# Group-normalised sign convolution, binary weights from samples, scaled and added to input

A Trainium2 kernel in raw Bass, and a series of changes to it. Each change is traced through the code, then its result is given.

The kernel normalises each image by group statistics, takes signs, convolves them with 3x3 sign weights, scales the sums by `alpha_sb` and adds the input held in `x_sb`. It first builds the weights over `LOADS` weight loads, and all five engines take part. It then walks the images in triples through `bodies`, which traces a first body, a hardware loop and a last body. The sync engine moves images, the scalar engine computes sums and signs, gpsimd the variances, the tensor engine the products, and the vector engine the statistics and outputs. Each engine runs its own instruction stream, and only counted semaphores such as `signs_done`, `low_done` and `out_done` order one engine or transfer against another.

## The inputs

The reference program's inputs, by name, type and shape:

~~~text
x: float32 [64, 256, 28, 28]
L0_conv_M: float32 [256, 256, 3, 3]
L0_conv_Z: float32 [8, 256, 256, 3, 3]
L0_conv_alpha: float32 [256, 1, 1]
L0_conv_rv: float32 [1, 8]
~~~

## The kernel

This version passes the check below. Parts that the changes do not touch are left out, as marked.

~~~python
from contextlib import ExitStack
import concourse.bass as bass
from concourse import mybir
P = 128
ALU = mybir.AluOpType
ACT = mybir.ActivationFunctionType
BF16 = mybir.dt.bfloat16
F32 = mybir.dt.float32
F32R = mybir.dt.float32r
I32 = mybir.dt.int32
I16 = mybir.dt.int16
U16 = mybir.dt.uint16
GROUPS = 32
GN_EPS = 1e-5
Z_SCALE = 100.0
PACK = 4095
FRACTION = 65536.0
TRI = 3
BODY = 4
TOP_ROWS = 17
SPLIT = 14
STAT_LEAD = 2
OWN_SLOTS = 4
ZR = 3
MR = 2
QR = 4
ACT_DRAWS = 3
def conv_preact(nc, x, M, Z, alpha, rv, out):
    N, C, H, W = x.shape
    K, CO, CI, KH, KW = Z.shape
    HALVES = C // P
    assert H == W and HALVES == 2 and CO == C and CI == C and KH == 3 and KW == 3
    TRIPLES = N // TRI
    BODIES = TRIPLES // BODY
    assert N % TRI == 1 and TRIPLES % BODY == 1 and BODIES > 3 and BODY % 2 == 0
    assert SPLIT * P < PACK / 2 and 9 * C - SPLIT * P < PACK / 2 and 9 * C * (PACK + 1) < 2 ** 24
    PIX = H * W
    HALF_PIX = PIX // 2
    PITCH = W + 1
    SPAN = H * PITCH
    TILES = TRI + 2
    TOP_PIX = TOP_ROWS * PITCH - 1
    MIDDLE = TOP_ROWS * PITCH
    REST = SPAN - 1 - MIDDLE
    HALF_SPAN = SPAN // 2
    SIDE_PIX = (REST // 2 + 1, REST // 2 - 1)
    assert REST % 4 == 2 and HALF_SPAN % PITCH == 0 and TOP_PIX % 2 == 0 and TRI * SIDE_PIX[0] <= 512 and TOP_PIX <= 512
    SLOTS = TRI * BODY
    SIGNS = (H + 2) * PITCH + 2
    TAPS = KH * KW
    CB = 32
    CW = CB * TAPS
    UNITS = HALVES * CI // CB
    LOADS = UNITS // 2
    PARTS = P // CB
    GROUP_UNITS = UNITS // HALVES
    CPG = C // GROUPS
    BLOCK = 32
    assert BLOCK % CPG == 0 and TRI * 4 <= BLOCK
    BUILD_AT = GROUP_UNITS // 2
    TAP_ROUNDS = 3
    QUAD = 32
    ROW_ORDER = (1, 0, 2)
    KQ = P // QUAD
    assert K // KQ == 2 and TAPS == 9
    CONST_STEPS = 2 * 4 + 3 + 1 + 1 + KQ
    DONE_EARLY = UNITS - 2
    PRODUCTS = HALVES * TAPS
    Z_FLOATS = ZR * K * 2 * CW
    X_FLOATS = max(SLOTS * HALVES * PIX, OWN_SLOTS * HALVES * PIX + Z_FLOATS)
# ... lines 71 to 75 left out
    with ExitStack() as ctx:
        def sb(name, shape, dt):
            return ctx.enter_context(nc.sbuf_tensor(name, shape, dt))
        def psum(name, shape, dt):
            return ctx.enter_context(nc.psum_tensor(name, shape, dt))
        def sem(name):
            return ctx.enter_context(nc.semaphore(name))
# ... lines 83 to 89 left out
        low = sb("low", [P, 2, TRI, SPAN], F32)
        rv_sb = sb("rv_sb", [P, K], F32)
        alpha_sb = sb("alpha_sb", [P, HALVES], F32)
        ident = sb("ident", [P, 3, P], BF16)
        one = sb("one", [P, P], F32)
# ... lines 95 to 108 left out
        shift = sb("shift", [P, BODY, TRI, 2], F32)
        x_sb = x_flat[:, 0:SLOTS * HALVES * PIX].rearrange("p (s h f) -> p s h f", h=HALVES, f=PIX)
        z_sb = x_flat[:, OWN_SLOTS * HALVES * PIX:OWN_SLOTS * HALVES * PIX + Z_FLOATS].rearrange(
            "p (r q j f) -> p r q j f", r=ZR, q=K // KQ, j=KQ)
        z_sq = whole[:].bitcast(F32).rearrange("p r t f -> p (r t f)")[:, 0:2 * K * CW].rearrange(
            "p (k f) -> p k f", k=K)
        low_flat = low[:].rearrange("p r t f -> p (r t f)")
        inv = low_flat[:, 0:QR * CW].rearrange("p (r f) -> p r f", r=QR)
        w = low_flat[:, QR * CW:2 * QR * CW].rearrange("p (r f) -> p r f", r=QR)
        w_sign = low_flat[:, 2 * QR * CW:2 * QR * CW + HALVES * PARTS * CW].bitcast(BF16).rearrange(
            "p (c h f) -> p c h f", c=HALVES, h=HALVES)
        conv_ps = [psum(f"conv_ps{i}", [P, 512], F32) for i in range(TILES)]
        wt_ps = [psum(f"wt_ps{i}", [P, 512], F32) for i in range(3)]
        q_ps = [conv_ps[2], conv_ps[3], conv_ps[4], wt_ps[0]]
        a_ps = wt_ps[1:3]
        taps_ps = [conv_ps[1], conv_ps[1], conv_ps[1], conv_ps[2], conv_ps[3], wt_ps[1]]
        rv_loaded = sem("rv_loaded")
        alpha_loaded = sem("alpha_loaded")
        part_loaded = [[sem(f"part_loaded{p}_{i}") for i in range(ZR)] for p in range(K // KQ)]
        x_loaded = [sem(f"x_loaded{i}") for i in range(SLOTS)]
        stored = [sem(f"stored{i}") for i in range(SLOTS)]
        const_step = sem("const_step")
        borders_zero = sem("borders_zero")
        mix_step = sem("mix_step")
        z_squares_done = sem("z_squares_done")
        dve_squares_done = sem("dve_squares_done")
        m_squares_done = sem("m_squares_done")
        q_done = sem("q_done")
        a_first_done = sem("a_first_done")
        a_done = sem("a_done")
# ... lines 139 to 162 left out
        def loaded(c, p):
            return part_loaded[p][c % ZR], 16 * (KQ + 1 - p) * (c // ZR + 1)
        def part_number(c, p, u=0):
            return 2 * c + p + 1 + (u if c == LOADS - 1 and p == 1 else 0)
        ALONE = (0, 1, 5)
        def alone(n):
            return len([i for i in ALONE if i < n]) if isinstance(n, int) else len(ALONE)
        def need(eng, s, value):
            if not (isinstance(value, int) and value <= 0):
                eng.wait_ge(s, value)
        def bodies(eng, body):
            body(0, BODY, True, False)
            with eng.Fori(1, BODIES - 1, 1) as r:
                body(r, BODY, False, False)
            body(BODIES - 1, BODY, False, True)
        def width(t, last):
            return 1 if last and t == BODY + 1 else 0 if last and t > BODY + 1 else TRI
        def slot_of(t, j):
            return (TRI * t + j) % SLOTS
        def laps(t, j):
            return (TRI * t + j) // SLOTS
        def columns(b):
            return TOP_PIX if b < TRI else TRI * SIDE_PIX[b - TRI] if b < TILES else HALF_SPAN
        END, ONE = BODY, BODY + 1
        FIRST = tuple(TILES + i for i in range(2 * TRI))
        LAST = tuple((END, b) for b in FIRST) + ((ONE, TILES), (ONE, TILES + 1))
        BEFORE = (TRIPLES - 1) * TRI * HALVES
        def first_tile(k):
            return 0 if isinstance(k, int) and k <= 0 else k * TILES + 1
        LAST_TILE = first_tile(TRIPLES - 1)
        def bank(b):
            return (b + 1) % TILES
        def tile_ahead(t, i, first):
            return FIRST[-1 - i] if first and t == 1 else TILES - 1 - i
        def flat_tile(v, b):
            return v if b < TRI or b >= TILES else v.rearrange("p (j f) -> p j f", j=TRI)
        def image_tile(v, b, skip=0, drop=0):
            if b < TRI:
                return v[:, b, skip:TOP_PIX - drop]
            if b >= TILES:
                j, half = divmod(b - TILES, 2)
                return v[:, j, half * HALF_SPAN + skip:(half + 1) * HALF_SPAN - drop]
            start = MIDDLE + (0, SIDE_PIX[0])[b - TRI]
            return v[:, :, start + skip:start + SIDE_PIX[b - TRI] - drop]
        def sums_of_tile(b, at, skip, drop):
            if b < TRI or b >= TILES:
                return conv_ps[at][:, skip:columns(b) - drop]
            v = conv_ps[at][:, 0:columns(b)].rearrange("p (j f) -> p j f", j=TRI)
            return v[:, :, skip:SIDE_PIX[b - TRI] - drop]
        block = ctx.enter_context(nc.Block())
        @block.sync
        def _(sp):
            def load_weights(c):
                b, h = divmod(c, HALVES)
                need(sp, q_done, 2 * (c - ZR + 1))
                need(sp, z_squares_done, 2 * (c - ZR + 1))
                need(sp, dve_squares_done, 2 * (c - ZR + 1))
                need(sp, m_squares_done, c - ZR + 1)
                cols = slice(b * 2 * CW, (b + 1) * 2 * CW)
                for kq in range(K // KQ):
                    for j in range(KQ):
                        sp.dma_start(z_sb[:, c % ZR, kq, j], z_v[kq, h, :, :, j, cols]
                                     ).then_inc(part_loaded[kq][c % ZR], 16)
                    if kq == 0:
                        sp.dma_start(m_sb[:, c % ZR], m_v[h * P:(h + 1) * P, cols]
                                     ).then_inc(part_loaded[kq][c % ZR], 16)
            def load(r, t, j, first):
                if not (first and laps(t, j) == 0):
                    sp.wait_ge(stored[slot_of(t, j)], (r + laps(t, j)) * 16)
                sp.dma_start(x_sb[:, slot_of(t, j)], x_v[r * SLOTS + TRI * t + j]).then_inc(x_loaded[slot_of(t, j)], 16)
            def store(r, t, j):
                sp.wait_ge(out_done, (r * SLOTS + TRI * t + j + 1) * HALVES)
                sp.dma_start(out_v[r * SLOTS + TRI * t + j], x_sb[:, slot_of(t, j)]).then_inc(stored[slot_of(t, j)], 16)
            for c in range(LOADS):
                load_weights(c)
                if c == 1:
                    load(0, 0, 0, True)
            for i in range(1, SLOTS):
                if i == OWN_SLOTS:
                    sp.wait_ge(q_done, UNITS)
                    sp.wait_ge(z_squares_done, part_number(LOADS - 1, 1, 1))
                    sp.wait_ge(dve_squares_done, part_number(LOADS - 1, 1, 1))
                load(0, i // TRI, i % TRI, True)
            def body(r, count, first, last):
                for t in range(count):
                    store(r, t, 0)
                    store(r, t, 1)
                    if width(t + BODY, last) > 0:
                        load(r, t + BODY, 0, first)
                    store(r, t, 2)
                    for j in range(1, width(t + BODY, last)):
                        load(r, t + BODY, j, first)
            bodies(sp, body)
            def store_rows(t, j, r0, r1):
                n = (BODIES - 1) * SLOTS + TRI * t + j
                sp.dma_start(out_v[n][:, :, r0 * W:r1 * W],
                             x_sb[:, slot_of(t, j), :, r0 * W:r1 * W]).then_inc(stored[slot_of(t, j)], 16)
            for j in range(TRI):
                sp.wait_ge(out_done, BEFORE + (j + 1) * HALVES)
                store_rows(END, j, 0, H)
            sp.wait_ge(rows_done, HALVES)
            store_rows(ONE, 0, 0, H // 2)
            sp.wait_ge(out_done, N * HALVES)
            store_rows(ONE, 0, H // 2, H)
            for n in range(SLOTS):
                sp.wait_ge(stored[n], 16 * (len(range(n, N, SLOTS)) + (1 if n == slot_of(ONE, 0) else 0)))
        @block.tensor
        def _(pe):
            def q_sums(c, p):
# ... lines 272 to 322 left out
            def products(t, b, at, n0, n1):
# ... lines 324 to 334 left out
                return mm
            def first_products(t, b, at, images, number, begun=0):
                need(pe, low_done, number - TILES + 1)
                if begun < TAPS:
                    pe.wait_ge(signs_done, images * HALVES - 1)
                    products(t, b, at, begun, TAPS)
                pe.wait_ge(signs_done, images * HALVES)
                products(t, b, at, TAPS, SPLIT).then_inc(first_done, 1)
            def rest_products(t, b, at, number):
                pe.wait_ge(part_done, number + 1)
                products(t, b, at, SPLIT, PRODUCTS).then_inc(rest_done, 1)
# ... lines 346 to 363 left out
            pe.wait_ge(w_sign_done, UNITS)
            for n in range(TAP_ROUNDS, HALVES * TAP_ROUNDS):
                pack(n, 1)
            products(0, FIRST[1], 1, 0, TAPS)
            def first_triple():
                pe.wait_ge(act_wts_done, 3)
                first_products(0, FIRST[0], 0, 1, 0, TAPS)
                first_products(0, FIRST[1], 1, 1, 1, TAPS)
                pe.wait_ge(act_wts_done, 4)
                rest_products(0, FIRST[0], 0, 0)
                rest_products(0, FIRST[1], 1, 1)
                for i in range(2, 2 * TRI):
                    first_products(0, FIRST[i], i % TILES, i // 2 + 1, i)
                    if i > 2:
                        rest_products(0, FIRST[i - 1], (i - 1) % TILES, i - 1)
            def body(r, count, first, last):
                for t in range(count):
                    k = r * BODY + t
                    if first and t == 0:
                        first_triple()
                        continue
                    for b in range(TILES):
                        number = first_tile(k) + b
                        first_products(t, b, bank(b), k * TRI + min(b + 1, TRI), number)
                        if b == 0:
                            rest_products(t - 1, tile_ahead(t, 0, first), bank(TILES - 1), number - 1)
                        else:
                            rest_products(t, b - 1, bank(b - 1), number - 1)
            bodies(pe, body)
            for i, (t, b) in enumerate(LAST):
                images = N if t == ONE else N - TRI + (b - TILES) // 2
                first_products(t, b, bank(i), images, LAST_TILE + i)
                t, b = LAST[i - 1] if i > 0 else (END - 1, TILES - 1)
                rest_products(t, b, bank(i - 1), LAST_TILE + i - 1)
            rest_products(ONE, TILES + 1, bank(len(LAST) - 1), LAST_TILE + len(LAST) - 1)
        @block.scalar
        def _(act):
            act.dma_start(rv_sb[:], rv.to_broadcast([P, K])).then_inc(rv_loaded, 16)
            for h in range(HALVES):
                act.dma_start(alpha_sb[:, h:h + 1], alpha_v[h]).then_inc(alpha_loaded, 16)
            def part_squares(c, p, c0=0, c1=2 * CW):
                act.wait_ge(*loaded(c, p))
                if p == 0:
                    need(act, a_first_done, c)
                else:
                    need(act, a_done, 2 * c)
                nc.scalar.activation(z_sq[:, p * KQ:p * KQ + ACT_DRAWS, c0:c1], z_sb[:, c % ZR, p, 0:ACT_DRAWS, c0:c1],
                                     ACT.Square).then_inc(z_squares_done, 1)
            def unit_inv(c):
                act.wait_ge(a_full, c + 1)
                need(act, w_done, c - QR + 1)
                nc.scalar.activation(inv[:, c % QR], m_sq[:, c // 2 % MR, c % 2 * CW:(c % 2 + 1) * CW],
                                     ACT.Abs_reciprocal_sqrt).then_inc(inv_done, 1)
            def unit_sign(c):
                act.wait_ge(w_done, c + 1)
                b, h = divmod(c // 2, HALVES)
                ch, slot = divmod(b * 2 + c % 2, PARTS)
                nc.scalar.activation(w_sign[:, ch, h, slot * CW:(slot + 1) * CW], w[:, c % QR],
                                     ACT.Sign).then_inc(w_sign_done, 1)
            def copy_taps(n):
                ch, g = divmod(n, TAP_ROUNDS)
                act.wait_ge(taps_done, n + 1)
                nt = TAPS // TAP_ROUNDS
                g = ROW_ORDER[g]
                nc.scalar.activation(wts[:, ch, g * nt:(g + 1) * nt].rearrange("p t o -> p (t o)"),
                                     taps_ps[n][:, 0:nt * P], ACT.Copy).then_inc(act_wts_done, 1)
            def sums(r, t, j, block=None):
                block = t % BODY if block is None else block
                act.wait_ge(x_loaded[slot_of(t, j)], (r + laps(t, j) + 1) * 16)
                n = r * SLOTS + TRI * t + j
                need(act, act_sums_done, (n - alone(n)) * 2)
                x0 = x_sb[:, slot_of(t, j), 0]
                nc.scalar.activation(unread[:, 0], x0, ACT.Copy, scale=1.0 / PIX,
                                     accum_out=chan[:, block, j, 0:1]).then_inc(act_sums_done, 1)
                nc.scalar.activation(unread[:, 1], x0, ACT.Square, scale=1.0 / W,
                                     accum_out=chan[:, block, j, 1:2]).then_inc(act_sums_done, 1)
            def deviation(g, t, j0, j1):
                act.wait_ge(var_done, g + 1)
                nc.scalar.activation(rstd[:, t % BODY, j0:j1], var_eps[:, t % BODY, j0:j1],
                                     ACT.Abs_reciprocal_sqrt).then_inc(rstd_done, 1)
            def half_signs(k, g, t, j, h):
                act.wait_ge(shift_done, g + 1)
                need(act, rest_done, first_tile(k - 1))
                o = signs[:, t % 2 * TRI + j, h, PITCH:(H + 1) * PITCH].rearrange(
                    "p (a b) -> p a b", b=PITCH)[:, :, 1:W + 1]
                nc.scalar.activation(o, x_sb[:, slot_of(t, j), h].rearrange("p (a b) -> p a b", b=W), ACT.Sign,
                                     bias=shift[:, t % BODY, j, h:h + 1],
                                     scale=rstd[:, t % BODY, j, h:h + 1]).then_inc(signs_done, 1)
            def image_signs(k, g, t, j):
                for h in range(HALVES):
                    half_signs(k, g, t, j, h)
            def fraction(b, at, number):
                act.wait_ge(first_done, number + 1)
                need(act, whole_done, number - TILES + 1)
                nc.scalar.activation(part[:, at, 0:columns(b)], conv_ps[at][:, 0:columns(b)], ACT.Copy,
                                     scale=-FRACTION / PACK, bias=FRACTION / 2).then_inc(part_done, 1)
            for c in range(LOADS - 1):
                part_squares(c, 0)
                if c >= 1:
                    unit_inv(2 * c - 2)
                    unit_inv(2 * c - 1)
                if c == BUILD_AT + 2:
                    copy_taps(1)
                part_squares(c, 1)
                if c >= 1:
                    unit_sign(2 * c - 2)
                    unit_sign(2 * c - 1)
                if c == LOADS - 4:
                    deviation(0, 0, 0, 1)
                    act.wait_ge(borders_zero, 3)
                if c == LOADS - 3:
                    half_signs(0, 0, 0, 0, 0)
                if c == LOADS - 2:
                    half_signs(0, 0, 0, 0, 1)
            part_squares(LOADS - 1, 0)
            unit_inv(UNITS - 4)
            unit_inv(UNITS - 3)
            part_squares(LOADS - 1, 1, 0, CW)
            part_squares(LOADS - 1, 1, CW, 2 * CW)
            unit_sign(UNITS - 4)
            unit_inv(UNITS - 2)
            unit_sign(UNITS - 3)
            unit_inv(UNITS - 1)
            unit_sign(UNITS - 2)
            unit_sign(UNITS - 1)
            for n in range(TAP_ROUNDS, HALVES * TAP_ROUNDS):
                copy_taps(n)
            def first_triple():
                sums(0, 0, 2, BODY - 1)
                fraction(FIRST[0], 0, 0)
                deviation(1, 0, 1, 2)
                fraction(FIRST[1], 1, 1)
                image_signs(0, 1, 0, 1)
                deviation(2, 0, 2, TRI)
                image_signs(0, 2, 0, 2)
                fraction(FIRST[2], 2, 2)
                sums(0, 1, 0)
                fraction(FIRST[3], 3, 3)
                sums(0, 1, 1)
                fraction(FIRST[4], 4, 4)
                deviation(TRI, 1, 0, TRI)
                image_signs(1, TRI, 1, 0)
                fraction(FIRST[5], 0, 5)
                image_signs(1, TRI, 1, 1)
                image_signs(1, TRI, 1, 2)
            def second_triple():
                fraction(0, bank(0), first_tile(1))
                sums(0, 2, 0)
                sums(0, 2, 1)
                fraction(1, bank(1), first_tile(1) + 1)
                sums(0, 2, 2)
                fraction(2, bank(2), first_tile(1) + 2)
                sums(0, 3, 0)
                deviation(TRI + 1, 2, 0, TRI)
                image_signs(2, TRI + 1, 2, 0)
# ... lines 519 to 521 left out
                image_signs(2, TRI + 1, 2, 2)
                sums(0, 3, 1)
                sums(0, 3, 2)
            def body(r, count, first, last):
                for t in range(count):
                    k = r * BODY + t
                    if first and t == 0:
                        first_triple()
                        continue
                    if first and t == 1:
                        second_triple()
                        continue
                    later, then = width(t + STAT_LEAD, last), width(t + 1, last)
                    late = first and t == 2
                    for b in range(TILES):
                        if b < later and not late:
                            sums(r, t + STAT_LEAD, b)
                        fraction(b, bank(b), first_tile(k) + b)
                        if b < later and late:
                            sums(r, t + STAT_LEAD, b)
                        if b == (2 if late else 1):
                            deviation(k + 3, t + 1, 0, then)
                        if 2 <= b < 2 + then:
                            image_signs(k + 1, k + 3, t + 1, b - 2)
            bodies(act, body)
            for i, (t, b) in enumerate(LAST):
                fraction(b, bank(i), LAST_TILE + i)
                if i == 1:
                    deviation(TRIPLES + 2, ONE, 0, 1)
                if i == 2:
                    image_signs(TRIPLES, TRIPLES + 2, ONE, 0)
        @block.gpsimd
        def _(pool):
            made = [0]
            def after(ins):
                made[0] += 1
                ins.then_inc(const_step, 1)
                pool.wait_ge(const_step, made[0])
            after(nc.gpsimd.memset(select[:], 0.0))
            for k in range(KQ):
                after(nc.gpsimd.affine_select(out=select[:, k], in_=select[:, k], compare_op=ALU.not_equal, fill=1.0,
                                              base=-k, pattern=[[-KQ, QUAD]], channel_multiplier=1))
            after(nc.gpsimd.memset(one[:], 0.0))
            after(nc.gpsimd.affine_select(out=one[:], in_=one[:], compare_op=ALU.not_equal, fill=1.0, base=0,
                                          pattern=[[-1, P]], channel_multiplier=1))
            after(nc.gpsimd.memset(hundredth[:], 1.0 / Z_SCALE))
            after(nc.gpsimd.affine_select(out=hundredth[:], in_=hundredth[:], compare_op=ALU.is_ge, fill=0.0, base=0,
                                          pattern=[[-KQ, QUAD]], channel_multiplier=1))
            after(nc.gpsimd.affine_select(out=hundredth[:], in_=hundredth[:], compare_op=ALU.is_ge, fill=0.0,
                                          base=KQ - 1, pattern=[[KQ, QUAD]], channel_multiplier=-1))
            for k, value in enumerate((1.0, PACK + 1.0, -1.0)):
                after(nc.gpsimd.memset(ident[:, k], 0.0))
                after(nc.gpsimd.affine_select(out=ident[:, k], in_=ident[:, k], compare_op=ALU.not_equal, fill=value,
                                              base=0, pattern=[[-1, P]], channel_multiplier=1))
            after(nc.gpsimd.memset(chan[:], 0.0))
            border = signs[:].bitcast(F32).rearrange("p s h f -> p (s h) f")
            rows = border[:, :, PITCH:(H + 1) * PITCH].rearrange("p n (a b) -> p n a b", b=PITCH)
            nc.gpsimd.memset(border[:, :, 0:PITCH], 0.0).then_inc(borders_zero, 1)
            nc.gpsimd.memset(rows[:, :, :, 0:1], 0.0).then_inc(borders_zero, 1)
            nc.gpsimd.memset(border[:, :, (H + 1) * PITCH:SIGNS], 0.0).then_inc(borders_zero, 1)
            def variance(g, t, j0, j1, spot=None):
                pool.wait_ge(grp_done, g + 1)
                v = slice(j0, j1)
                spot = t % BODY if spot is None else spot
                mean = grp[:, spot, v, 0:4:2]
                nc.gpsimd.tensor_tensor(mean_sq[:, t % BODY, v], mean, mean, ALU.mult).then_inc(var_step, 1)
                pool.wait_ge(var_step, g * 2 + 1)
                nc.gpsimd.tensor_tensor(var[:, t % BODY, v], grp[:, spot, v, 1:4:2], mean_sq[:, t % BODY, v],
                                        ALU.subtract).then_inc(var_step, 1)
            for i in range(TRI):
                variance(i, 0, i, i + 1, BODY + i)
            def body(r, count, first, last):
                for t in range(count):
                    if width(t + 1, last) > 0:
                        variance(r * BODY + t + 3, t + 1, 0, width(t + 1, last))
            bodies(pool, body)
            variance(TRIPLES + 2, ONE, 0, 1)
        @block.vector
        def _(dve):
            dve.wait_ge(rv_loaded, 16)
            dve.wait_ge(const_step, 1 + KQ)
            for kq in range(K // KQ):
                nc.vector.tensor_scalar(mix[:, kq], select[:, 0], rv_sb[:, kq * KQ:kq * KQ + 1], None,
                                        ALU.mult).then_inc(mix_step, 1)
            for k in range(1, KQ):
                for kq in range(K // KQ):
                    dve.wait_ge(mix_step, (k - 1) * (K // KQ) + kq + 1)
                    nc.vector.scalar_tensor_tensor(out=mix[:, kq], in0=select[:, k],
                                                   scalar=rv_sb[:, kq * KQ + k:kq * KQ + k + 1], in1=mix[:, kq],
                                                   op0=ALU.mult, op1=ALU.add).then_inc(mix_step, 1)
            def part_squares(c, p, c0=0, c1=2 * CW):
                dve.wait_ge(*loaded(c, p))
                if p == 0:
                    need(dve, a_first_done, c)
                else:
                    need(dve, a_done, 2 * c)
                z = z_sb[:, c % ZR, p, ACT_DRAWS:KQ, c0:c1]
                nc.vector.tensor_tensor(z_sq[:, p * KQ + ACT_DRAWS:(p + 1) * KQ, c0:c1], z, z,
                                        ALU.mult).then_inc(dve_squares_done, 1)
            def m_squares(c):
                need(dve, inv_done, 2 * (c - MR + 1))
                nc.vector.tensor_tensor(m_sq[:, c % MR], m_sb[:, c % ZR], m_sb[:, c % ZR],
                                        ALU.mult).then_inc(m_squares_done, 1)
            def unit_a_sum(c):
                dve.wait_ge(a_done, c + 1)
                dve.wait_ge(m_squares_done, c // 2 + 1)
                m = m_sq[:, c // 2 % MR, c % 2 * CW:(c % 2 + 1) * CW]
                nc.vector.tensor_tensor(m, a_ps[c % 2][:, 0:CW], m, ALU.add).then_inc(a_full, 1)
            def unit_w(c):
                dve.wait_ge(inv_done, c + 1)
                dve.wait_ge(q_done, c + 1)
                need(dve, w_sign_done, c - QR + 1)
                nc.vector.tensor_tensor(w[:, c % QR], q_ps[c % 4][:, 0:CW], inv[:, c % QR],
                                        ALU.mult).then_inc(w_done, 1)
            def copy_taps(n):
                ch, g = divmod(n, TAP_ROUNDS)
                dve.wait_ge(taps_done, n + 1)
                nt = TAPS // TAP_ROUNDS
                g = ROW_ORDER[g]
                nc.vector.tensor_copy(wts[:, ch, g * nt:(g + 1) * nt].rearrange("p t o -> p (t o)"),
                                      taps_ps[n][:, 0:nt * P]).then_inc(dve_wts_done, 1)
            def steps(n):
                return alone(n) * 6 + (n - alone(n)) * 3
            def stats_of_both(i, q0, q1):
                dve.wait_ge(x_loaded[i], 16)
                for q in range(q0, q1):
                    h, a = divmod(q, 2)
                    nc.vector.bn_stats(bn[:, i % TRI, q],
                                       x_sb[:, i, h, a * HALF_PIX:(a + 1) * HALF_PIX]).then_inc(bn_step, 1)
# ... lines 651 to 663 left out
            def half_stats(r, t, j):
                dve.wait_ge(x_loaded[slot_of(t, j)], (r + laps(t, j) + 1) * 16)
                for a in range(2):
                    nc.vector.bn_stats(bn[:, j, a], x_sb[:, slot_of(t, j), 1, a * HALF_PIX:(a + 1) * HALF_PIX]
                                       ).then_inc(bn_step, 1)
                dve.wait_ge(bn_step, steps(r * SLOTS + TRI * t + j) + 2)
            def half_sums(r, t, j, block=None):
                c = chan[:, t % BODY if block is None else block, j]
                n = steps(r * SLOTS + TRI * t + j)
                nc.vector.bn_aggr(c[:, 2:4], bn[:, j, 0:2].rearrange("p c k -> p (c k)")).then_inc(bn_step, 1)
                dve.wait_ge(bn_step, n + 3)
                nc.vector.scalar_tensor_tensor(out=c[:, 3:4], in0=c[:, 2:3], scalar=c[:, 2:3], in1=c[:, 3:4],
                                               op0=ALU.mult, op1=ALU.add).then_inc(dve_sums_done, 1)
            def sums(r, t, j, between):
                half_stats(r, t, j)
                between()
                half_sums(r, t, j)
            def bounded(g, t, j0, j1):
                dve.wait_ge(var_step, (g + 1) * 2)
                nc.vector.tensor_scalar(var_eps[:, t % BODY, j0:j1], var[:, t % BODY, j0:j1], 0.0, GN_EPS, ALU.max,
                                        ALU.add).then_inc(var_done, 1)
            def group_turn(g, t, images, block=None):
                need(dve, act_sums_done, (images - alone(images)) * 2)
                dve.wait_ge(dve_sums_done, images)
                nc.vector.transpose(by_value[:, t % 2], chan[:, t % BODY if block is None else block].rearrange("p j k -> p (j k)")
                                    ).then_inc(grp_step, 1)
            def group_add(g, t):
                dve.wait_ge(grp_step, g * 3 + 1)
                nc.vector.reduce_sum(group_sum[:, t % 2], by_value[:, t % 2].rearrange("p (g c) -> p g c", c=CPG),
                                     axis=mybir.AxisListType.X).then_inc(grp_step, 1)
            def group_scale(g, t):
                dve.wait_ge(grp_step, g * 3 + 2)
                nc.vector.tensor_scalar(group_mean[:, t % 2], group_sum[:, t % 2], 1.0 / CPG, None,
                                        ALU.mult).then_inc(grp_step, 1)
            def group_back(g, t, spot=None):
                spot = t % BODY if spot is None else spot
                dve.wait_ge(grp_step, g * 3 + 3)
                nc.vector.transpose(grp[:, spot].rearrange("p (g c) k -> p g (c k)", c=CPG // 4),
                                    group_mean[:, t % 2].unsqueeze(2).to_broadcast([P, BLOCK // CPG, CPG])
                                    ).then_inc(grp_done, 1)
            def negative_mean(g, t, j0, j1, spot=None):
                spot = t % BODY if spot is None else spot
                dve.wait_ge(rstd_done, g + 1)
                nc.vector.scalar_tensor_tensor(out=shift[:, t % BODY, j0:j1], in0=grp[:, spot, j0:j1, 0:4:2],
                                               scalar=-1.0, in1=rstd[:, t % BODY, j0:j1], op0=ALU.mult,
                                               op1=ALU.mult).then_inc(shift_done, 1)
            def high(v):
                return v.bitcast(I16)[..., 1::2]
            def high_sum(k, t, b, at, number):
                dve.wait_ge(rest_done, number + 1)
                need(dve, out_done, (k - 1) * TRI * HALVES)
                fractions = part[:, at, 0:columns(b)].bitcast(U16)[:, 0::2]
                nc.vector.scalar_tensor_tensor(out=image_tile(whole[:, t % 2], b),
                                               in0=flat_tile(conv_ps[at][:, 0:columns(b)], b),
                                               scalar=FRACTION / PACK, in1=flat_tile(fractions, b), op0=ALU.mult,
                                               op1=ALU.add).then_inc(whole_done, 1)
            def low_sum(k, t, b, at, number):
                dve.wait_ge(whole_done, number + 1)
                nc.vector.scalar_tensor_tensor(out=image_tile(low[:, t % 2], b),
                                               in0=image_tile(high(whole[:, t % 2]), b), scalar=-float(PACK),
                                               in1=flat_tile(conv_ps[at][:, 0:columns(b)], b), op0=ALU.mult,
                                               op1=ALU.add).then_inc(low_done, 1)
            def tile_sums(k, t, b, at, number):
                high_sum(k, t, b, at, number)
                low_sum(k, t, b, at, number)
            def outputs(t, j, tiles, done, r0=0, r1=H):
                dve.wait_ge(low_done, tiles)
                for h, v in ((1, high(whole[:, t % 2, j])), (0, low[:, t % 2, j])):
                    v = v.rearrange("p (a b) -> p a b", b=PITCH)[:, r0:r1, 0:W]
                    o = x_sb[:, slot_of(t, j), h].rearrange("p (a b) -> p a b", b=W)[:, r0:r1]
                    ins = nc.vector.scalar_tensor_tensor(out=o, in0=v, scalar=alpha_sb[:, h:h + 1], in1=o, op0=ALU.mult,
                                                         op1=ALU.add)
                    if done is not None:
                        ins.then_inc(done, 1)
            def group_steps(g, t, images, spot, block=None):
                group_turn(g, t, images, block)
                group_add(g, t)
                group_scale(g, t)
                group_back(g, t, spot)
            for c in range(LOADS - 1):
                part_squares(c, 0)
                m_squares(c)
                if c >= 1:
                    unit_w(2 * c - 2)
                    unit_w(2 * c - 1)
                if c == BUILD_AT + 1:
                    copy_taps(0)
                part_squares(c, 1)
                if c == 2:
                    stats_of_both(0, 0, 4)
                if c == 3:
                    sums_of_both(0)
                    group_steps(0, 0, 1, BODY)
                if c == LOADS - 4:
                    bounded(0, 0, 0, 1)
# ... lines 759 to 767 left out
            part_squares(LOADS - 1, 1, CW, 2 * CW)
            copy_taps(2)
            unit_a_sum(UNITS - 2)
            unit_a_sum(UNITS - 1)
            unit_w(UNITS - 2)
            unit_w(UNITS - 1)
            stats_of_both(1, 0, 4)
            sums_of_both(1)
            group_steps(1, 0, 2, BODY + 1)
            half_stats(0, 0, 2)
            bounded(1, 0, 1, 2)
            negative_mean(1, 0, 1, 2, BODY + 1)
            half_sums(0, 0, 2, BODY - 1)
            group_steps(2, 0, TRI, BODY + 2, BODY - 1)
            def first_triple():
                high_sum(0, 0, FIRST[0], 0, 0)
                bounded(2, 0, 2, TRI)
                low_sum(0, 0, FIRST[0], 0, 0)
                negative_mean(2, 0, 2, TRI, BODY + 2)
                sums(0, 1, 0, lambda: tile_sums(0, 0, FIRST[1], 1, 1))
                sums(0, 1, 1, lambda: None)
                stats_of_both(2 * TRI - 1, 0, 4)
                sums_of_both(2 * TRI - 1)
                tile_sums(0, 0, FIRST[2], 2, 2)
                group_steps(TRI, 1, 2 * TRI, 1)
                high_sum(0, 0, FIRST[3], 3, 3)
                bounded(TRI, 1, 0, TRI)
                low_sum(0, 0, FIRST[3], 3, 3)
                negative_mean(TRI, 1, 0, TRI)
                for j in range(TRI):
                    sums(0, 2, j, lambda: None)
            def body(r, count, first, last):
                for t in range(count):
                    k = r * BODY + t
                    if first and t == 0:
                        first_triple()
                        continue
                    later, then = width(t + STAT_LEAD, last), width(t + 1, last)
                    start = first_tile(k)
                    turn = {1: 3, 2: 1}.get(t, 0) if first else 0
                    for b in range(TILES):
                        if b == turn:
                            group_turn(k + 3, t + 1, k * TRI + TRI + then)
                        if b == turn + 1:
                            group_back(k + 3, t + 1)
                        if b >= 2 and b - 2 < later and b > 2:
                            sums(r, t + STAT_LEAD, b - 2, lambda: tile_sums(k, t, b - 2, bank(b - 2), start + b - 2))
                        elif b >= 2:
                            tile_sums(k, t, b - 2, bank(b - 2), start + b - 2)
                        elif b == 0 and later > 0:
                            sums(r, t + STAT_LEAD, 0, lambda: tile_sums(k - 1, t - 1, tile_ahead(t, 1, first),
                                                                        bank(TILES - 2), start - 2))
                        else:
                            tile_sums(k - 1, t - 1, tile_ahead(t, 1 - b, first), bank(TILES - 2 + b), start + b - 2)
                        if 1 <= b < 1 + TRI:
                            outputs(t - 1, b - 1, start, out_done)
                        if b == turn:
                            group_add(k + 3, t + 1)
                            group_scale(k + 3, t + 1)
                        if b == turn + 1:
                            bounded(k + 3, t + 1, 0, then)
                        if b == min(turn + 2, TILES - 1):
                            negative_mean(k + 3, t + 1, 0, then)
            dve.wait_ge(alpha_loaded, 16 * HALVES)
            bodies(dve, body)
            group_turn(TRIPLES + 2, ONE, N)
            tile_sums(TRIPLES - 2, END - 1, TRI, bank(TRI), LAST_TILE - 2)
            group_add(TRIPLES + 2, ONE)
            group_scale(TRIPLES + 2, ONE)
            tile_sums(TRIPLES - 2, END - 1, TRI + 1, bank(TRI + 1), LAST_TILE - 1)
            group_back(TRIPLES + 2, ONE)
            outputs(END - 1, 0, LAST_TILE, out_done)
            bounded(TRIPLES + 2, ONE, 0, 1)
            for i, (t, b) in enumerate(LAST):
                k, end = TRIPLES - 1 + t - END, LAST_TILE + i + 1
                tile_sums(k, t, b, bank(i), LAST_TILE + i)
# ... lines 844 to 849 left out
                if half == 0:
                    outputs(t, j, end, rows_done if t == ONE else None, 0, H // 2)
                else:
                    outputs(t, j, end, out_done, H // 2, H)
_INS = ['x', 'L0_conv_M', 'L0_conv_Z', 'L0_conv_alpha', 'L0_conv_rv']
def kernel(**inputs):
# ... lines 856 to 861 left out
    for name in _INS:
        a = _np.ascontiguousarray(inputs[name])
        arrays[f"in_{name}_dram"] = a
        args.append(nc.dram_tensor(f"in_{name}_dram", a.shape, _mybir.dt.from_np(a.dtype), kind="ExternalInput").ap())
    args.append(nc.dram_tensor("out_0_dram", inputs["x"].shape, _mybir.dt.float32, kind="ExternalOutput").ap())
# ... lines 867 to 870 left out
~~~

## The check

Each version is built for the chip and then run in the instruction-level simulator with its race detector on. The run must end, and the outputs must be finite and agree with the reference within bounds. A version can fail by a data race (a PSUM bank conflict among them), a semaphore race, a deadlock, NaN or inf, wrong values, a read of memory that it has not written, or a refusal by the build. The simulator fills memory that was never written with NaN and refuses most reads of bytes that still belong to an earlier tile.

## Change 1, to the kernel above

~~~diff
--- before.py
+++ after.py
@@ -122,8 +122,7 @@
         q_ps = [conv_ps[2], conv_ps[3], conv_ps[4], wt_ps[0]]
         a_ps = wt_ps[1:3]
         taps_ps = [conv_ps[1], conv_ps[1], conv_ps[1], conv_ps[2], conv_ps[3], wt_ps[1]]
-        rv_loaded = sem("rv_loaded")
-        alpha_loaded = sem("alpha_loaded")
+        consts_loaded = sem("consts_loaded")
         part_loaded = [[sem(f"part_loaded{p}_{i}") for i in range(ZR)] for p in range(K // KQ)]
         x_loaded = [sem(f"x_loaded{i}") for i in range(SLOTS)]
         stored = [sem(f"stored{i}") for i in range(SLOTS)]
@@ -398,9 +397,9 @@
             rest_products(ONE, TILES + 1, bank(len(LAST) - 1), LAST_TILE + len(LAST) - 1)
         @block.scalar
         def _(act):
-            act.dma_start(rv_sb[:], rv.to_broadcast([P, K])).then_inc(rv_loaded, 16)
+            act.dma_start(rv_sb[:], rv.to_broadcast([P, K])).then_inc(consts_loaded, 16)
             for h in range(HALVES):
-                act.dma_start(alpha_sb[:, h:h + 1], alpha_v[h]).then_inc(alpha_loaded, 16)
+                act.dma_start(alpha_sb[:, h:h + 1], alpha_v[h]).then_inc(consts_loaded, 16)
             def part_squares(c, p, c0=0, c1=2 * CW):
                 act.wait_ge(*loaded(c, p))
                 if p == 0:
@@ -470,7 +469,7 @@
                     unit_sign(2 * c - 1)
                 if c == LOADS - 4:
                     deviation(0, 0, 0, 1)
-                    act.wait_ge(borders_zero, 3)
+                    act.wait_ge(borders_zero, 1)
                 if c == LOADS - 3:
                     half_signs(0, 0, 0, 0, 0)
                 if c == LOADS - 2:
@@ -598,7 +597,7 @@
             variance(TRIPLES + 2, ONE, 0, 1)
         @block.vector
         def _(dve):
-            dve.wait_ge(rv_loaded, 16)
+            dve.wait_ge(consts_loaded, 16 * (1 + HALVES))
             dve.wait_ge(const_step, 1 + KQ)
             for kq in range(K // KQ):
                 nc.vector.tensor_scalar(mix[:, kq], select[:, 0], rv_sb[:, kq * KQ:kq * KQ + 1], None,
@@ -828,7 +827,6 @@
                             bounded(k + 3, t + 1, 0, then)
                         if b == min(turn + 2, TILES - 1):
                             negative_mean(k + 3, t + 1, 0, then)
-            dve.wait_ge(alpha_loaded, 16 * HALVES)
             bodies(dve, body)
             group_turn(TRIPLES + 2, ONE, N)
             tile_sums(TRIPLES - 2, END - 1, TRI, bank(TRI), LAST_TILE - 2)
~~~

The change counts the `rv_sb` and `alpha_sb` loads on one semaphore, `consts_loaded`, awaited once when the vector engine starts, and lowers the scalar engine's wait on `borders_zero` from 3 to 1. Two things are to be checked: whether the `consts_loaded` wait covers every later read of `rv_sb` and `alpha_sb`, and whether all three border memsets are finished before `products` reads the borders of `signs`.

Three transfers raise `consts_loaded`: one of `rv_sb` and two of `alpha_sb`, 16 each, 48 in all. `dve.wait_ge(consts_loaded, 16 * (1 + HALVES))` asks for all 48, so no partial mix satisfies it. The `mix` instructions read `rv_sb` and `outputs` reads `alpha_sb`, both on the vector engine behind that wait. It covers them.

The three memsets touch row 0, column 0 and the tail, none of which `half_signs` writes. A count of 1 awaits only one of them directly. Yet `deviation(0, 0, 0, 1)`, ahead of `half_signs`, waits on `var_done`, which `bounded(0, 0, 0, 1)` raises after two `var_step` increments from `variance`, issued behind the memsets. The Trainium skill's "GPSIMD Engine Reference" states that each core starts an instruction after finishing its share of the previous one, and completion needs all eight cores. Those increments therefore mean finished memsets. `signs_done` is raised behind this chain, and so is the last of the `UNITS` increments of `w_sign_done` that the early `products(0, FIRST[1], 1, 0, TAPS)` follows. The first `TAPS` products of `FIRST[0]`, among the lines left out, read signs of image 0, which `half_signs` writes behind this chain.

Verdict: it passes the check.

Result: the version passed the check.

## Change 2, on top of change 1

~~~diff
--- before.py
+++ after.py
@@ -573,11 +573,7 @@
                 after(nc.gpsimd.affine_select(out=ident[:, k], in_=ident[:, k], compare_op=ALU.not_equal, fill=value,
                                               base=0, pattern=[[-1, P]], channel_multiplier=1))
             after(nc.gpsimd.memset(chan[:], 0.0))
-            border = signs[:].bitcast(F32).rearrange("p s h f -> p (s h) f")
-            rows = border[:, :, PITCH:(H + 1) * PITCH].rearrange("p n (a b) -> p n a b", b=PITCH)
-            nc.gpsimd.memset(border[:, :, 0:PITCH], 0.0).then_inc(borders_zero, 1)
-            nc.gpsimd.memset(rows[:, :, :, 0:1], 0.0).then_inc(borders_zero, 1)
-            nc.gpsimd.memset(border[:, :, (H + 1) * PITCH:SIGNS], 0.0).then_inc(borders_zero, 1)
+            nc.gpsimd.memset(signs[:].bitcast(F32), 0.0).then_inc(borders_zero, 1)
             def variance(g, t, j0, j1, spot=None):
                 pool.wait_ge(grp_done, g + 1)
                 v = slice(j0, j1)
~~~

The change replaces the three border memsets of `signs` with one memset of the whole buffer, which increments `borders_zero` once. Two things are to be checked: whether the scalar engine's wait on `borders_zero` puts the whole memset before the first write of `half_signs`, and whether every border element of `signs` that `products` reads is zeroed by it.

`nc.gpsimd.memset(signs[:].bitcast(F32), 0.0).then_inc(borders_zero, 1)` also writes the interior, so it shares bytes with `half_signs`. Its increment is attached to the memset and fires when the whole instruction completes, taking the count from 0 to 1. With `LOADS` equal to 8, the scalar engine passes `act.wait_ge(borders_zero, 1)` in trip 4. The two `half_signs` calls for image 0 stand in trips 5 and 6, and every `image_signs` comes later. One increment against a wait of 1 puts all the zeros before the first sign.

Each plane has `SIGNS = (H + 2) * PITCH + 2` elements. `half_signs` writes `H * W` of them, columns `1:W + 1` of the rows in `PITCH:(H + 1) * PITCH`. The other `2 * PITCH + H + 2` are the first row, column 0 and the tail. The memset takes `signs[:]` unsliced, so it zeroes all of these, and `half_signs` leaves them alone. `first_products` waits on `signs_done`, and the early `products(0, FIRST[1], 1, 0, TAPS)` on `w_sign_done` at 16; both counts are reached only behind the scalar engine's wait. The first `TAPS` products of `FIRST[0]`, among the lines left out, read signs of image 0, which `half_signs` writes behind that wait.

Verdict: it passes the check.

Result: the version passed the check.

## Change 3, on top of change 2

~~~diff
--- before.py
+++ after.py
@@ -488,7 +488,7 @@
             for n in range(TAP_ROUNDS, HALVES * TAP_ROUNDS):
                 copy_taps(n)
             def first_triple():
-                sums(0, 0, 2, BODY - 1)
+                sums(0, 0, 2)
                 fraction(FIRST[0], 0, 0)
                 deviation(1, 0, 1, 2)
                 fraction(FIRST[1], 1, 1)
~~~

The change drops the `BODY - 1` argument from the scalar engine's `sums(0, 0, 2)`, so its two accumulator outputs go to block 0 of `chan`. Two things are to be checked: whether those writes are ordered against the vector engine's earlier transposes of block 0 of `chan`, and whether `group_turn` for image 2 reads the block that holds the sums of both engines.

Without the argument, `block = t % BODY` is 0, so the scalar engine writes `chan[:, 0, 2, 0:2]`. `group_turn` transposes the whole block, every `j` included. For image 0 the order holds: `deviation(0, 0, 0, 1)` follows that transpose through `var_done`. For image 1, `group_steps(1, 0, 2, BODY + 1)` waits for `dve_sums_done` at 2, and its scalar count is `(2 - alone(2)) * 2`, which is 0 and dropped by `need`. In the other direction, `unit_sign(UNITS - 1)` follows `unit_w(UNITS - 1)`, issued before `stats_of_both(1, 0, 4)`, and `deviation(1, 0, 1, 2)` stands behind `sums(0, 0, 2)`. The transpose and the write are unordered, a data race on `chan`. On a chip that overlap alone reaches, within `grp`, only `grp[:, BODY + 1, 2]`, while `variance` and `negative_mean` for image 1 read index 1.

For image 2, `group_steps(2, 0, TRI, BODY + 2, BODY - 1)` transposes block 3. The vector half lies there, but the scalar half lies in block 0, so zeros stand in its place. This second fault comes later on the vector engine.

Verdict: it fails with a data race.

Result: the version failed with a data race.

~~~text
RaceCondition: Single-core race (core 0)
READ(chan) without proper synchronization with prior op WRITE(chan) which is Activation instruction #60, but this READ is only synchronized with Activation instructions through #54.
Prior Instruction I-2810 : ACT Activation wait:S[x_loaded2]>=16 out=[dt.bfloat16@unread_set:[[1568, 128], [1, 784]], dt.float32@chan_set+8:[[128, 128], [1, 1]]] in=[dt.float32@x_sb_set+3136:[[20096, 128], [1, 784]], 0, 0.0012755102040816326, 0] func=ActivationFunctionType.Copy  update:S[act_sums_done]++1
Current Instruction I-3953 : DVE StreamTranspose wait:S[dve_sums_done]>=2 out=[dt.float32@by_value_set:[[64, 128], [1, 32]]] in=[dt.float32@chan_set:[[128, 128], [1, 32]]]  update:S[grp_step]++1
~~~

## Change 4, to the kernel above

~~~diff
--- before.py
+++ after.py
@@ -828,7 +828,6 @@
                             bounded(k + 3, t + 1, 0, then)
                         if b == min(turn + 2, TILES - 1):
                             negative_mean(k + 3, t + 1, 0, then)
-            dve.wait_ge(alpha_loaded, 16 * HALVES)
             bodies(dve, body)
             group_turn(TRIPLES + 2, ONE, N)
             tile_sums(TRIPLES - 2, END - 1, TRI, bank(TRI), LAST_TILE - 2)
~~~

The change removes the vector engine's wait on `alpha_loaded` before `bodies(dve, body)`. Two things are to be checked: whether a wait that remains in the vector block orders both `alpha_sb` transfers before the first read of `alpha_sb` in `outputs`, and whether the transfers that increment `alpha_loaded` are certain to have finished by the end of the kernel.

The scalar queue carries three transfers: `rv_sb`, raising `rv_loaded`, then the two columns of `alpha_sb`, raising `alpha_loaded` to 32. The vector block opens with `dve.wait_ge(rv_loaded, 16)`, which counts the first transfer only. The first `outputs` call, in trip `t == 1`, waits for `low_done` at `first_tile(1)`, which is 6. That count comes from `low_sum`, fed by `whole_done` and `rest_done`; these follow image loads and products, not the alpha transfers. The Trainium skill's page "DMA: Bandwidth & Descriptors" states that completion is not first-in-first-out per issuing engine, and that only the full count, not an intermediate value, shows a transfer's data has all landed. `outputs` takes `h` equal to 1 first, so its read of `alpha_sb[:, 1:2]` is unordered against the transfer writing that column: a data race.

At the end the sync engine waits on `stored[n]`, raised by output stores. Those follow `out_done` or `rows_done` from the same unguarded instructions, so this wait does not establish that the alpha transfers finished either. The read in `outputs` comes before it.

Verdict: it fails with a data race.

Result: the version failed with a data race.

~~~text
RaceCondition: Single-core race (core 0)
READ(alpha_sb) without proper synchronization with prior op WRITE(alpha_sb) that updates alpha_loaded to 32, but this READ only waited on alpha_loaded >= 0. The prior op is SDMA packets on HWDGE queue of Activation (qActDynamicHW) engines 0,1,2,3,4,5,6,7,8,9,10,11,12,13,14,15 (#2 on engine 0).
Prior Instruction I-2668 : ACT DMACopy out=[dt.float32@alpha_sb_set+1:[[2, 128], [1, 1]]] in=[dt.float32@in_L0_conv_alpha_dram_set+128:[[1, 128], [1, 1]]] queue=qActDynamicHW mode=Copy oob_is_err=True cce_op=AluOpType.bypass single_packet=False ant_dge_precooked=True  update:S[alpha_loaded]+=16
[cut]
~~~
